# A change to a kernel

A Trainium2 kernel in raw Bass. Each change is traced through the code before it is run; then its result is given, and at the end why.

## The inputs

The reference program's inputs, by name, type and shape:

~~~text
L0_attn_x: float32 [4, 1024, 128]
L0_attn_qkv_w: float32 [128, 384]
L0_attn_qkv_b: float32 [384]
L0_attn_out_w: float32 [128, 128]
L0_attn_out_b: float32 [128]
L0_ffn_router_w: float32 [8, 128]
L0_ffn_rg: float32 [8, 128, 512]
L0_ffn_ru: float32 [8, 128, 512]
L0_ffn_rd: float32 [8, 512, 128]
L0_ffn_sg: float32 [128, 1024]
L0_ffn_su: float32 [128, 1024]
L0_ffn_sd: float32 [1024, 128]
L1_attn_ln_gamma: float32 [128]
L1_attn_ln_beta: float32 [128]
L1_attn_Wq: float32 [128, 128]
L1_attn_bq: float32 [128]
L1_attn_Wk: float32 [128, 128]
L1_attn_bk: float32 [128]
L1_attn_Wv: float32 [128, 128]
L1_attn_bv: float32 [128]
L1_attn_Wo: float32 [128, 128]
L1_attn_bo: float32 [128]
L1_attn_mu: float32 [1, 1, 1, 1]
L1_ffn_wqkv: float32 [2, 128, 1536]
L1_ffn_q_scale: float32 [2, 64]
L1_ffn_k_scale: float32 [2, 64]
L1_ffn_wo: float32 [2, 512, 128]
L1_ffn_ln_g: float32 [2, 128]
L1_ffn_ln_b: float32 [2, 128]
L1_ffn_w1: float32 [2, 128, 682]
L1_ffn_b1: float32 [2, 682]
L1_ffn_w2: float32 [2, 341, 128]
L1_ffn_b2: float32 [2, 128]
L2_attn_g: float32 [1]
L2_attn_uv_w: float32 [640, 128]
L2_attn_gamma: float32 [2, 128]
L2_attn_beta: float32 [2, 128]
L2_attn_w_rel: float32 [255]
L2_attn_o_w: float32 [128, 256]
L2_attn_res_scale: float32 [128]
L2_ffn_router_w: float32 [8, 128]
L2_ffn_wg: float32 [8, 128, 512]
L2_ffn_wu: float32 [8, 128, 512]
L2_ffn_wd: float32 [8, 512, 128]
L3_attn_Wq: float32 [128, 128]
L3_attn_Wk: float32 [128, 128]
L3_attn_Wv: float32 [128, 128]
L3_attn_Wb: float32 [16, 128]
L3_attn_Wo: float32 [128, 128]
L3_attn_conv_q: float32 [128, 4]
L3_attn_conv_k: float32 [128, 4]
L3_attn_conv_v: float32 [128, 4]
L3_attn_o_norm_w: float32 [8]
L3_ffn_W1: float32 [128, 512]
L3_ffn_b1: float32 [512]
L3_ffn_quantum_phases: float32 [512]
L3_ffn_quantum_weights_real: float32 [512]
L3_ffn_quantum_weights_imag: float32 [512]
L3_ffn_W2: float32 [512, 128]
L3_ffn_b2: float32 [128]
~~~

## The kernel

This version passes the check below. Parts that the changes do not touch are left out, as marked.

~~~python
from contextlib import ExitStack
import numpy as np
import concourse.bass as bass
from concourse import mybir
F32 = mybir.dt.float32
BF16 = mybir.dt.bfloat16
I32 = mybir.dt.int32
ALU = mybir.AluOpType
ACT = mybir.ActivationFunctionType
AX = mybir.AxisListType.X
NT = 4096
NC = 32
NB = 4
T = 1024
# ... lines 15 to 21 left out
    def up(self, key=None, by=1):
        self.n += by
        self.at[key] = self.n
        return self.sem, by
class Rehearsal:
    def then_inc(self, sem, by):
        return self
# ... lines 29 to 36 left out
    def wait_ge(self, signal, key=LAST):
        if key is LAST:
            count = signal.n
        else:
            count = signal.at[key] if self.real else signal.at.get(key, 0)
        if self.met.get(signal, 0) < count:
            self.met[signal] = count
            if self.real:
                self.op.wait_ge(signal.sem, count)
# ... lines 46 to 48 left out
    def take(self, e, bank, key, *until):
        for signal, event in self.until.get(bank, ()):
            e.wait_ge(signal, event)
        self.until[bank] = until
        self.of[key] = bank
        return bank
class Ring:
    def __init__(self, *banks):
        self.b, self.i = banks, 0
    def next(self):
        b = self.b[self.i % len(self.b)]
        self.i += 1
        return b
# ... lines 62 to 108 left out
def program(nc, a, out):
    ctx = ExitStack()
    with ctx:
        core = Core(nc, ctx)
        sb, dram, stage, sig = core.sb, core.dram, core.stage, core.sig
        PS = ctx.enter_context(nc.psum_tensor("PS", [128, 8, 512], F32))
        PM, PV, SC = sig("pe_products"), sig("pe_weighted"), sig("pe_scores")
        AC, PW = sig("act_done"), sig("act_weights")
        DV, DG = sig("dve_done"), sig("dve_gated")
        PO = sig("pool_done")
# ... lines 119 to 128 left out
        def take(e, bank, key, *until):
            return core.banks.take(e, bank, key, *until)
        def bank(key):
            return core.banks.of[key]
# ... lines 133 to 163 left out
        def turn_pe(e, src, tag, ring, wait, evac, n=NC):
# ... lines 165 to 170 left out
        def turn_act(e, dst, tag, n=NC):
            for j in range(1, n // 4, 2):
                e.wait_ge(PM, (tag, "turn", j))
                e.op.copy(dst[:, 512 * j:512 * j + 512], PS[:, bank((tag, "turn", j)), :]).then_inc(
                    *AC.up((tag, "turned", j)))
        def turn_dve(e, dst, tag, n=NC):
            for j in range(0, n // 4, 2):
                e.wait_ge(PM, (tag, "turn", j))
                e.op.tensor_copy(dst[:, 512 * j:512 * j + 512], PS[:, bank((tag, "turn", j)), :]).then_inc(
# ... lines 180 to 183 left out
                e.op.tensor_scalar(dst[:, 512 * j:512 * j + 512], PS[:, bank((tag, "turn", j)), :], scale, bias,
                                   ALU.mult, ALU.add).then_inc(*DV.up((tag, "turned", j)))
# ... lines 186 to 216 left out
        def attention(first, wq, wk, wv, bq, bk, bvb, wo, extra, load, row, mix=None):
            with ExitStack() as c:
# ... lines 219 to 335 left out
                def pe(e):
# ... lines 337 to 353 left out
                    for what, *i in order():
# ... lines 355 to 438 left out
                        elif what == "proj":
# ... lines 440 to 444 left out
                            t.then_inc(*PM.up(("proj", b, j)))
                def act(e):
# ... lines 447 to 451 left out
                    for what, *i in order():
# ... lines 453 to 482 left out
                        elif what == "evac" and first:
# ... lines 484 to 487 left out
                            e.op.copy(OS[:], PS[:, PVB, :]).then_inc(*AC.up(("os", p)))
                def dve(e):
                    def then():
                        e.wait_ge(DV)
                        return e.op
# ... lines 493 to 503 left out
                    for what, *i in order():
# ... lines 505 to 569 left out
                        elif what == "divide":
# ... lines 571 to 577 left out
                            for side in range(2):
                                h = 8 * side + p % 8
                                e.op.tensor_tensor(
                                    ATT[:, :, 8 * h:8 * h + 8].rearrange("p (f c) d -> p f c d", f=2),
                                    view[:, side, :, :, 0:8],
                                    rc[:, side].unsqueeze(3).broadcast_to([128, 2, 4, 8]), ALU.mult).then_inc(
                                    *DV.up(("att", p)))
                        elif what == "turn":
                            b, j = i
                            e.wait_ge(PM, ("turn", b, j))
                            if j:
                                e.wait_ge(PM, ("proj", b, 0))
                            elif b:
                                e.wait_ge(PM, ("proj", b - 1, 1))
                            e.op.tensor_copy(ATT_T[:], PS[:, MISC, :]).then_inc(*DV.up(("turn", b, j)))
                        elif what == "proj":
                            b, j = i
                            xo = X[:, 8 * b + 4 * j:8 * b + 4 * j + 4, :]
                            e.wait_ge(PM, ("proj", b, j))
# ... lines 597 to 600 left out
                            e.op.tensor_tensor(xo, rows4(MISC), xo, ALU.add).then_inc(*DV.up(("proj", b, j)))
# ... lines 602 to 604 left out
                def pool(e):
                    def then():
                        e.wait_ge(PO)
                        return e.op
# ... lines 609 to 616 left out
                    for what, *i in order():
# ... lines 618 to 626 left out
                        elif what == "split":
                            b, qi, hf = i
                            pt = part[hf]
                            e.wait_ge(DV, ("qk", b, qi, hf, NX - 1))
# ... lines 631 to 643 left out
                def sp(e):
                    if load:
                        load(e)
                    if first:
                        e.wait_ge(DV, "ones")
                        for x in Kx:
                            for lo in (KP, 64 + KP):
                                e.op.dma_start(x[lo:lo + 2, :, :].rearrange("p h (a n) -> p (h a) n", a=2),
                                               part[0][0][0:2, :].unsqueeze(1).broadcast_to([2, 8, 512])).then_inc(
                                    *ONES.up("ones", 16))
                    for what, *i in order():
# ... lines 655 to 660 left out
                        elif what == "fetch":
# ... lines 662 to 665 left out
                            if u > 1:
                                e.wait_ge(SC, ("unit", u - 2))
# ... lines 668 to 676 left out
                        elif what == "send":
# ... lines 678 to 682 left out
                            if p > 7:
                                e.wait_ge(SC, ("unit", p // 4 - 2))
# ... lines 685 to 701 left out
        class Mixture:
# ... lines 703 to 716 left out
            def zeros(self, e):
                e.wait_ge(PO, "zero")
                e.op.dma_start(GX[0:SLOTS].rearrange("(n p) f -> p n f", p=128),
                               self.zero[:].unsqueeze(1).broadcast_to([128, SLOTS // 128, 128])).then_inc(
# ... lines 721 to 778 left out
            def route_dve(self, e):
# ... lines 780 to 784 left out
                def then():
                    e.wait_ge(DV)
                    return e.op
# ... lines 788 to 848 left out
                else:
                    TH, TC, GE, best = self.TH, self.TC, self.GE, self.best
                    thb = TH[:].bitcast(F32).unsqueeze(1).broadcast_to([128, NC, 8])
                    then().memset(TH[:], 0).then_inc(*DV.up())
                    for bit in range(28, -1, -2):
                        e.wait_ge(DV)
                        for k in range(3):
                            e.op.tensor_scalar(TC[:, k, :], TH[:], (k + 1) << bit, None, ALU.bitwise_or).then_inc(
                                *DV.up())
                        e.wait_ge(DV)
                        for k in range(3):
                            e.op.tensor_tensor(
                                GE[:, k, :, :], W[:],
                                TC[:, k, :].bitcast(F32).unsqueeze(1).broadcast_to([128, NC, 8]), ALU.is_ge).then_inc(
# ... lines 863 to 867 left out
                        e.op.scalar_tensor_tensor(
                            out=cnt[:], in0=PS[:, 3, 0:24].rearrange("p (k e) -> p k e", k=3), scalar=float(CAP),
                            in1=TC[:].bitcast(F32), op0=ALU.is_ge, op1=ALU.mult).then_inc(*DV.up())
# ... lines 871 to 941 left out
            def experts(self, also_pool=None, also_sp=None):
                ws, WE, slots, YE = self.ws, self.WE, self.slots, self.YE
                with ExitStack() as c:
# ... lines 945 to 980 left out
                    def pe(e):
                        pairs = Ring(0, 2)
                        for what, x in order():
# ... lines 984 to 990 left out
                            elif what == "up":
                                e.wait_ge(DV, ("flip", x))
                                e.wait_ge(WE[x % slots], x)
                                for f in range(4):
                                    for i in range(2):
                                        b = take(e, pairs.next(), ("gu"[i], x, f), (DV if i else AC, (x, f)))
# ... lines 997 to 1011 left out
                    def act(e):
                        for what, x in order():
                            if what == "up":
                                for f in range(4):
                                    n, b = 4 * x + f, bank(("g", x, f))
# ... lines 1017 to 1021 left out
                            elif what == "down":
# ... lines 1023 to 1025 left out
                                e.op.copy(YE[x % 2][:], PS[:, 6:8, :].rearrange("p a n -> p (a n)")[:, 0:640]
                                          ).then_inc(*AC.up(("down", x)))
                    def dve(e):
                        for what, x in order():
# ... lines 1030 to 1035 left out
                            elif what == "up":
                                for f in range(4):
                                    b = bank(("u", x, f))
# ... lines 1039 to 1046 left out
        def shared_expert(mix, sg, su, sd, load):
            nf = 8
            with ExitStack() as c:
# ... lines 1050 to 1063 left out
                def pe(e):
                    ring, ring2 = Ring(0, 1, 2, 4, 5), Ring(6, 7)
                    steps = mix.route_pe(e)
                    next(steps)
                    e.wait_ge(SH)
                    for what, j, f in order():
                        if what == "up":
                            xs = XT[:, 512 * j:512 * j + 512]
                            fs = slice(f * 128, (f + 1) * 128)
                            b = take(e, ring.next(), ("g", j, f), (AC, (j, f)))
                            e.op.matmul(PS[:, b, :], sg[:, fs], xs, start=True, stop=True).then_inc(
                                *PM.up(("g", j, f)))
                            b = take(e, ring.next(), ("u", j, f), (DV, (j, f)))
                            e.op.matmul(PS[:, b, :], su[:, fs], xs, start=True, stop=True).then_inc(
                                *PM.up(("u", j, f)))
                        elif what == "sums":
                            next(steps, None)
                        elif what == "down":
                            b = take(e, ring2.next(), ("d", j), (DV, ("x", j)))
# ... lines 1083 to 1089 left out
                def act(e):
                    mix.route_act(e)
                    for what, j, f in order():
                        if what == "up":
# ... lines 1094 to 1097 left out
                            e.op.activation(SG[i % 4][:], PS[:, bank(("g", j, f)), :], ACT.Silu).then_inc(
                                *AC.up((j, f)))
                def dve(e):
                    steps = mix.route_dve(e)
                    for what, j, f in order():
                        if what == "route":
                            next(steps, None)
                        elif what == "up":
# ... lines 1106 to 1109 left out
                            e.op.tensor_tensor(H[j % 2][:, f, :], SG[(nf * j + f) % 4][:],
                                               PS[:, bank(("u", j, f)), :], ALU.mult).then_inc(*DV.up((j, f)))
                        elif what == "down":
                            e.wait_ge(PM, ("d", j))
                            xo = chunk4(X, j)
                            e.op.tensor_tensor(xo, rows4(bank(("d", j))), xo, ALU.add).then_inc(*DV.up(("x", j)))
# ... lines 1116 to 1119 left out
        def norm_twice(gb, load):
            with ExitStack() as c:
# ... lines 1122 to 1128 left out
                def act(e):
                    e.wait_ge(DV, "var")
                    e.op.activation(rs[:], rs[:], ACT.Sqrt).then_inc(*AC.up("root"))
# ... lines 1132 to 1140 left out
                def dve(e):
                    def then():
                        e.wait_ge(DV)
                        return e.op
# ... lines 1145 to 1147 left out
                    e.wait_ge(AC, "root")
# ... lines 1149 to 1171 left out
        def shifted_act(e, dst, tag):
            for j in range(8):
                e.wait_ge(PM, (tag, "s", j))
                e.op.copy(dst[0:64, 512 * j:512 * j + 512], PS[0:64, j, :]).then_inc(*AC.up((tag, "s", j)))
# ... lines 1176 to 1183 left out
        def local_attention(l):
            Y, HT = XN, XT
            QKB, VB, SB = 0, 2, 3
            W1 = sig("local_w1_in")
            MOVED = [sig(f"values_moved{i}") for i in range(3)]
            with ExitStack() as c:
# ... lines 1190 to 1194 left out
                TC = sb([128, 8, 2, 64], c=c)
# ... lines 1196 to 1201 left out
                QK = [sb([128, 1024], c=c) for _ in range(2)]
                SQ = [sb([128, 1024], c=c) for _ in range(2)]
                SN = [sb([128, 1024], c=c) for _ in range(2)]
                R = [sb([128, 32], c=c) for _ in range(3)]
                T1 = [sb([128, 1024], c=c) for _ in range(3)]
# ... lines 1207 to 1209 left out
                PT = [sb([128, 8, 128], c=c) for _ in range(2)]
# ... lines 1211 to 1213 left out
                def rounds(*steps):
                    for r in range(NC + 6):
                        for what, lag in steps:
                            n = r - lag
                            if what == "turn":
                                if n % 4 == 0 and n < NC - 4:
                                    yield what, n // 4 + 1
                            elif 0 <= n < NC:
                                yield what, n
                def lengths(n):
                    return R[n // 2 % 3][:, 16 * (n % 2):16 * (n % 2) + 16]
# ... lines 1225 to 1230 left out
                def sp(e):
                    e.op.dma_start(wqkv[:], a["L1_ffn_wqkv"][l]).then_inc(*W1.up("w", 16))
                    e.op.dma_start(xp[:], a["xpos"]).then_inc(*LD.up("w", 16))
                    for i, nme in enumerate(("q", "k")):
                        e.op.dma_start(sc[:, i, :],
                                       a[f"L1_ffn_{nme}_scale"][l].unsqueeze(0).broadcast_to([128, 64])).then_inc(
# ... lines 1237 to 1240 left out
                    for n in range(NC):
                        e.wait_ge(AC, ("v", n))
                        if n > 2:
                            e.wait_ge(PM, ("pv", n - 3))
# ... lines 1245 to 1248 left out
                def pe(e):
                    ring = Ring(5, 6, 7)
                    def turn(j):
                        b = take(e, ring.next(), ("turn", j), (AC, ("turn", j)), (DV, ("turn", j)))
                        for k in range(4):
                            t = e.op.transpose(PS[:, b, k * 128:(k + 1) * 128], Y[:, 4 * j + k, :], ident[:])
                        t.then_inc(*PM.up(("turn", j)))
                    def turned(n):
                        e.wait_ge(AC, ("turn", n // 4))
# ... lines 1258 to 1272 stand in the diff
                        elif what == "v":
                            turned(n)
                            take(e, VB, ("v", n), (AC, ("v", n)))
                            e.op.matmul(PS[:, VB, :], HT[:, 128 * n:128 * n + 128], wqkv[:, 1024:1536], start=True,
                                        stop=True).then_inc(*PM.up(("v", n)))
# ... lines 1278 to 1284 stand in the diff
                                                       ident[:])
                                t.then_inc(*PM.up(("qkT", n, o)))
                        elif what == "scores":
                            for u in range(2):
                                take(e, SB + u, ("s", n, u), (AC, ("exp", n, 6 + u)))
# ... lines 1290 to 1298 left out
                                    t = e.op.matmul(
                                        PS[64 * x:64 * x + 64, SB + h % 2, 128 * (h // 2):128 * (h // 2) + 128],
                                        QT[i][g:g + 64, h // 2, 64 * x:64 * x + 64], keys(n, g, h // 2, x),
                                        start=False, stop=h > 5)
                            t.then_inc(*PM.up(("s", n)))
# ... lines 1304 to 1310 stand in the diff
                                t.then_inc(*PM.up(("pT", n, u)))
                        elif what == "pv":
                            b = take(e, ring.next(), ("pv", n), (AC, ("oT", n)))
# ... lines 1314 to 1320 stand in the diff
                                            t = e.op.matmul(
                                                PS[64 * (h % 2):64 * (h % 2) + 64, b,
                                                   128 * k + 64 * x:128 * k + 64 * x + 64],
                                                (V[n % NV] if x else VA[n % 3])[:, 64 * h:64 * h + 64],
                                                PT[i][:, h, 64 * x:64 * x + 64], start=True, stop=True)
                            t.then_inc(*PM.up(("pv", n)))
                        elif what == "out":
                            b = take(e, ring.next(), ("out", n), (DV, ("y", n)))
# ... lines 1329 to 1332 left out
                                                stop=k == 3)
                            t.then_inc(*PM.up(("out", n)))
                def act(e):
                    def turn(j):
                        e.wait_ge(PM, ("turn", j))
# ... lines 1338 to 1345 stand in the diff
                        elif what == "proj":
# ... lines 1347 to 1357 stand in the diff
                            if n >= NV:
                                e.wait_ge(PM, ("pv", n - NV + 1))
                            e.op.copy(V[n % NV][:], PS[:, VB, :]).then_inc(*AC.up(("v", n)))
                        elif what == "root":
                            if n % 2:
                                r = R[n // 2 % 3]
                                e.wait_ge(DV, ("sum", n))
                                e.op.activation(r[:], r[:], ACT.Sqrt).then_inc(*AC.up(("root", n // 2)))
                        elif what == "qkT":
                            e.wait_ge(PM, ("qkT", n, 0))
                            if n > 1:
                                e.wait_ge(PM, ("s", n - 2))
                            e.op.copy(QT[i][:].rearrange("p k n -> p (k n)"), PS[:, bank(("qkT", n, 0)), :]).then_inc(
                                *AC.up(("qT", n)))
                        elif what == "scores":
                            e.wait_ge(DV, ("max", n))
                            if n > 1:
                                e.wait_ge(PM, ("pT", n - 2, 1))
                            for h in (0, 2, 4, 6, 1, 3, 5, 7):
# ... lines 1377 to 1388 stand in the diff
                                e.wait_ge(PM, ("out", n - 2))
                            e.op.copy(OT[i][:].rearrange("p k n -> p (k n)"), PS[:, bank(("pv", n)), :]).then_inc(
                                *AC.up(("oT", n)))
                def dve(e):
                    def then():
                        e.wait_ge(DV)
                        return e.op
                    def turn(j):
                        m = 511 if j % 2 else 512
                        e.wait_ge(PM, ("turn", j))
                        e.op.tensor_copy(HT[64:128, 512 * j + 1:512 * j + 1 + m],
                                         PS[64:128, bank(("turn", j)), 0:m]).then_inc(*DV.up(("turn", j)))
# ... lines 1401 to 1406 left out
                    for i, f in ((0, 8.0), (1, 1.0)):
                        for lo in (0, 32):
                            row = sc[:, i, lo:lo + 32].unsqueeze(1).broadcast_to([128, 8, 32])
# ... lines 1410 to 1412 left out
                            e.op.scalar_tensor_tensor(out=TC[:, :, i, lo:lo + 32], in0=xp[:, i, 0], scalar=f, in1=row,
                                                      op0=ALU.mult, op1=ALU.mult).then_inc(*DV.up())
                    for m in range(2):
                        for lo, at in ((0, (64, 0)), (64, (64, 128))):
                            for w in range(2):
                                e.op.tensor_copy(
                                    BB[lo:lo + 64, m, :, 64 * w:64 * w + 64],
# ... lines 1420 to 1458 stand in the diff
                                e.wait_ge(PM, ("s", n - 7))
                            e.op.tensor_copy(KT[:, :, 7 - n % 8, :, :],
                                             PS[:, bank(("qkT", n, 1)), :].rearrange("p (k w n) -> p k w n", k=4, w=2)
                                             ).then_inc(*DV.up(("kT", n)))
                        elif what == "scores":
# ... lines 1464 to 1468 left out
                                PS[:, SB:SB + 2, :].rearrange("p b (a n) -> p b a n", a=4), AX, ALU.max).then_inc(
                                *DV.up())
                            then().scalar_tensor_tensor(out=mx[i][:], in0=mx[i][:], scalar=-1.0, in1=lengths(n)[:, 0:8],
                                                        op0=ALU.mult, op1=ALU.mult).then_inc(*DV.up(("max", n)))
                        elif what == "share":
# ... lines 1474 to 1491 stand in the diff
                            sn = SN[i][:].rearrange("p (k h d) -> p k h d", k=2, h=8)
                            e.wait_ge(AC, ("qk", n))
                            if n > 1:
                                e.wait_ge(DV, ("rot", n - 2))
                            for lo in (0, 32):
                                e.op.tensor_tensor(
# ... lines 1498 to 1504 stand in the diff
                stage(pe=pe, act=act, dve=dve, pool=pool, sp=sp)
        def local_ffn(l):
            Y, HT = XN, XT
            with ExitStack() as c:
# ... lines 1509 to 1517 left out
                def col(v):
                    return v.unsqueeze(1)
                def sp(e):
                    e.op.dma_start(w1[:], a["L1_ffn_w1"][l]).then_inc(*LD.up("w", 16))
                    e.op.dma_start(b2[:], a["L1_ffn_b2"][l].unsqueeze(0).broadcast_to([128, 128])).then_inc(
# ... lines 1523 to 1539 left out
                def pe(e):
# ... lines 1541 to 1549 left out
                    ring, ring2 = Ring(*range(6)), Ring(6, 7)
                    e.wait_ge(LD, "w")
                    for what, j, k in order():
                        if what == "up":
# ... lines 1554 to 1558 left out
                            ba, bg = ring.next(), ring.next()
# ... lines 1560 to 1565 left out
                        else:
                            b = take(e, ring2.next(), ("d", j), (DV, ("y", j)))
# ... lines 1568 to 1574 left out
                def act(e):
# ... lines 1576 to 1579 left out
                    for what, j, k in order():
                        if what == "up":
# ... lines 1582 to 1585 left out
                            e.op.activation(SG[k][0:n, :], PS[0:n, bank(("g", j, k)), :], ACT.Gelu,
                                            bias=b1[0:n, 3 + k:4 + k]).then_inc(*AC.up((j, k)))
                def dve(e):
# ... lines 1589 to 1598 left out
                    for what, j, k in order():
                        if what == "up":
# ... lines 1601 to 1605 left out
                            e.op.scalar_tensor_tensor(
                                out=H[j % 2][0:n, k, :], in0=PS[0:n, bank(("a", j, k)), :], scalar=b1[0:n, k:k + 1],
                                in1=SG[k][0:n, :], op0=ALU.add, op1=ALU.mult).then_inc(*DV.up((j, k)))
                        else:
                            yo = chunk4(Y, j)
                            e.wait_ge(PM, ("d", j))
                            e.op.tensor_tensor(yo, rows4(bank(("d", j))), yo, ALU.add).then_inc(*DV.up(("y", j)))
                stage(pe=pe, act=act, dve=dve, sp=sp)
        def layer_two():
            sc = 128.0 ** -0.5
            with ExitStack() as c:
# ... lines 1617 to 1628 left out
                with ExitStack() as c1:
                    XS = sb([128, NC, 128], c=c1)
                    sv, cc = sb([128, NC], c=c1), sb([128, NC], c=c1)
                    def sp(e):
                        e.op.dma_start(gg[:], a["L2_attn_g"].unsqueeze(0).broadcast_to([128, 1])).then_inc(
                            *LD.up("g", 16))
                        mix.consts(e)
                        for t, src in ((w, a["L2w"]), (gam, a["L2g"]), (rope, a["rope2"].rearrange("k p t -> p k t")),
                                       (w254, a["L2_attn_w_rel"][254:255].unsqueeze(0).broadcast_to([128, 1])),
                                       (wr, a["L2r2"]), (ow, a["L2o"]),
                                       (res, a["L2_attn_res_scale"].unsqueeze(0).broadcast_to([128, 128]))):
                            e.op.dma_start(t[:], src).then_inc(*GC.up("w", 16))
                    def pe(e):
                        ring = Ring(*range(8))
# ... lines 1643 to 1647 left out
                        turn_pe(e, XN, "xn", ring, rows("xn"), alternate)
                        turn_pe(e, XS, "xs", ring, rows("xs"), alternate)
                    def act(e):
                        e.wait_ge(DV, "var")
                        e.op.activation(rs[:], rs[:], ACT.Sqrt).then_inc(*AC.up("root"))
# ... lines 1653 to 1664 left out
                    def dve(e):
                        def then():
                            e.wait_ge(DV)
                            return e.op
# ... lines 1669 to 1671 left out
                        e.wait_ge(AC, "root")
# ... lines 1673 to 1692 left out
                def unit(bs):
                    route = bs[0] == 0
                    last = bs[-1]
                    with ExitStack() as c1:
# ... lines 1697 to 1769 left out
                        def pe(e):
                            ring = Ring(0, 1, 2) if route else Ring(0, 1, 2, 3)
# ... lines 1772 to 1775 left out
                            for what, b, jb in order():
# ... lines 1777 to 1801 left out
                                elif what == "apply":
                                    e.wait_ge(AC, ("square", b, jb))
# ... lines 1804 to 1822 left out
                        def act(e):
                            for what, b, jb in order():
                                if what in ("base", "u"):
# ... lines 1826 to 1830 left out
                                    for x in range(2):
                                        for hf in range(2):
                                            e.wait_ge(PM, (what, b, x, hf))
                                            e.op.activation(dst[x][:, 512 * hf:512 * hf + 512],
                                                            PS[:, bank((what, b, x, hf)), :], ACT.Silu).then_inc(
# ... lines 1836 to 1845 left out
                                elif what == "score":
# ... lines 1847 to 1861 left out
                                    e.op.activation(kr[:], kr[:], ACT.Square).then_inc(*AC.up(("square", b, jb)))
                        def dve(e):
                            def then():
                                e.wait_ge(DV)
                                return e.op
# ... lines 1867 to 1870 left out
                            for what, b, jb in order():
# ... lines 1872 to 1904 left out
                                elif what == "out":
                                    if route:
                                        e.wait_ge(PO, ("res", 2 * b + 1))
                                    for j in range(2):
                                        e.wait_ge(PM, ("out", b, j))
                                        xo = X[:, 8 * b + 4 * j:8 * b + 4 * j + 4, :]
                                        then().tensor_tensor(xo, rows4(bank(("out", b, j))), xo, ALU.add).then_inc(
# ... lines 1912 to 1921 left out
        def delta_net():
            C = 4
            NG = T // C
# ... lines 1925 to 1927 left out
            with ExitStack() as c:
# ... lines 1929 to 1937 left out
                with ExitStack() as c1:
# ... lines 1939 to 1946 left out
                    PR, NH, SQ = XNf[:, 0:6 * NG], XNf[:, 2 * T:3 * T], XNf[:, 3 * T:4 * T]
# ... lines 1948 to 1955 left out
                    def pair(b):
                        return PS[:, b:b + 2, :].rearrange("p a n -> p (a n)")
                    def sp(e):
                        e.op.dma_start(w, a["L3w"]).then_inc(*LD.up("w", 16))
                        e.op.dma_start(cv[:], a["L3c"]).then_inc(*LD.up("w", 16))
                        for n, (k, b) in enumerate(work):
# ... lines 1962 to 1976 left out
                            if n == 7:
                                e.wait_ge(DV, "root")
# ... lines 1979 to 1989 left out
                        for m in range(2):
                            for bb in range(NB):
                                e.op.dma_start(EQ[halves(bb, m)], SQ[32 * bb:32 * bb + 16]).then_inc(
                                    *QI.up("squares", 16))
                    def pe(e):
# ... lines 1995 to 1999 left out
                        def squares(n):
                            k, b = work[n]
                            e.wait_ge(AC, ("square", n))
# ... lines 2003 to 2039 left out
                    def act(e):
# ... lines 2041 to 2045 left out
                        for n, (k, b) in enumerate(work):
# ... lines 2047 to 2049 left out
                            if n > 2:
                                e.wait_ge(FT[n % 3], n - 3)
                                if work[n - 3][0] == 1:
                                    e.wait_ge(DV, ("products", n - 3))
                                    e.wait_ge(AC, ("square", n - 3))
                            e.op.activation(SP[:, n % 3, :].rearrange("p (c n) -> p c n", c=C),
                                            pair(2 * (n % 2)).rearrange("p (n c) -> p c n", c=C), ACT.Silu).then_inc(
                                *AC.up(("silu", n)))
                            if k < 2:
# ... lines 2059 to 2061 left out
                                e.op.activation(SQ, SP[:, n % 3, :], ACT.Square).then_inc(*AC.up(("square", n)))
                            if n == 4:
# ... lines 2064 to 2067 left out
                                e.op.activation(NH, pair(4), ACT.Sqrt).then_inc(*AC.up("sqrt"))
                            if n == 8:
                                e.wait_ge(PM, "beta")
                                e.wait_ge(GI, "gram")
                                e.op.activation(BG[:].rearrange("p (c n) -> p c n", c=C),
                                                pair(6).rearrange("p (n c) -> p c n", c=C), ACT.Sigmoid).then_inc(
                                    *AC.up("beta"))
                    def dve(e):
                        def then():
                            e.wait_ge(DV)
                            return e.op
# ... lines 2079 to 2116 left out
                        then().reciprocal(NH, NH).then_inc(*DV.up("root"))
                        e.wait_ge(PM, ("n2", 7))
                        then().tensor_scalar(SQ, pair(4), 1e-12, 8e-6, ALU.max, ALU.mult).then_inc(*DV.up("squares"))
                        rk = RK[:].rearrange("p (c n) -> p c n", c=C)
                        bl = BL[:].rearrange("p (c n) -> p c n", c=C)
                        e.wait_ge(KI, "root")
# ... lines 2123 to 2139 left out
                        e.op.tensor_tensor(WV[:, 8:12].rearrange("p d c n -> p d (c n)"),
                                           WV[:, 8:12].rearrange("p d c n -> p d (c n)"),
                                           BL[:].unsqueeze(1).broadcast_to([128, 4, T]), ALU.mult).then_inc(*DV.up())
# ... lines 2143 to 2174 left out
                def sp(e):
                    for m in range(2):
                        e.op.dma_start(wo[64 * m:64 * m + 64], a["L3o"].rearrange("(x m d) f -> m x d f", m=2, d=4)[m]
                                       ).then_inc(*LD.up("w", 16))
                        e.op.dma_start(nw[64 * m:64 * m + 64], a["L3_attn_o_norm_w"][4 * m:4 * m + 4].unsqueeze(
                            0).broadcast_to([16, 4]).unsqueeze(2)).then_inc(*LD.up("w", 16))
                    for h in range(2):
                        e.wait_ge(DV, ("out", h))
                        if h:
                            e.wait_ge(PM, ("proj", 0, NB - 1))
# ... lines 2185 to 2188 left out
                def pe(e):
                    e.wait_ge(DV, "pairs")
                    def sums(g):
                        e.wait_ge(AC, ("square", g))
# ... lines 2193 to 2197 left out
                    for g in range(NGR + 1):
# ... lines 2199 to 2201 left out
                        for what, h, b in after(g):
                            if what == "proj":
# ... lines 2204 to 2209 left out
                                t.then_inc(*PM.up(("proj", h, b)))
                        if 1 < g < NGR:
                            sums(g - 2)
                def act(e):
                    def lay(g):
# ... lines 2215 to 2217 left out
                        e.op.copy(NS[i][:], WV[:, 0:8, :, ns].rearrange("p d c n -> p n c d")).then_inc(
                            *AC.up(("nw", g)))
                        e.op.copy(UP[i][:, :, :, :, 8], WV[:, 8:12, :, ns].rearrange("p m c n -> p n m c")).then_inc(
                            *AC.up(("v", g)))
                        e.op.copy(KS[i][:], KL[:, :, :, ns].rearrange("p d c n -> p n d c")).then_inc(
                            *AC.up(("k", g)))
                    def square(g):
# ... lines 2225 to 2227 left out
                        e.op.activation(SO[g % 2][:], WV[:, 8:12, :, G * g:G * g + G], ACT.Square).then_inc(
                            *AC.up(("square", g)))
                    lay(0)
                    for g in range(NGR + 1):
# ... lines 2232 to 2234 left out
                        for what, h, b in after(g):
                            if what == "norm":
                                e.wait_ge(DV, ("mean", h))
                                rs_ = RS[:, :, HALF * h:HALF * h + HALF]
                                e.op.activation(rs_, rs_, ACT.Sqrt).then_inc(*AC.up(("root", h)))
# ... lines 2240 to 2252 left out
                def dve(e):
                    def then():
                        e.wait_ge(DV)
                        return e.op
# ... lines 2257 to 2262 left out
                    def norm(h):
# ... lines 2264 to 2268 left out
                        e.wait_ge(AC, ("root", h))
# ... lines 2270 to 2305 left out
                def behind(e, g, norm):
                    for what, h, b in after(g):
                        if what == "norm":
                            norm(h)
                        else:
                            xo = X[:, 8 * b + 4 * h:8 * b + 4 * h + 4, :]
                            e.wait_ge(PM, ("proj", h, b))
                            e.op.tensor_tensor(xo, rows4(6 + b % 2), xo, ALU.add).then_inc(*DV.up(("x", h, b)))
                def pool(e):
                    def then():
                        e.wait_ge(PO)
                        return e.op
# ... lines 2318 to 2336 left out
        def phase_ffn():
# ... lines 2338 to 2344 left out
            with ExitStack() as c:
# ... lines 2346 to 2362 left out
                def sp(e):
# ... lines 2364 to 2370 left out
                    e.op.dma_start(b2[:], a["L3_ffn_b2"].unsqueeze(0).broadcast_to([128, 128])).then_inc(
# ... lines 2372 to 2377 left out
                def pe(e):
                    ring, ring2 = Ring(0, 2, 4), Ring(6, 7)
# ... lines 2380 to 2400 left out
                def act(e):
# ... lines 2402 to 2406 left out
                    e.op.activation(co[:], co[:], ACT.Sin).then_inc(*AC.up("cos"))
                    for what, n in order():
# ... lines 2409 to 2417 left out
                        elif what == "tail":
                            e.wait_ge(DV, ("part", n))
                            e.op.activation(Wt[n % 3][:], Wt[n % 3][:], ACT.Sin, scale=-2 * np.pi * (1 - 1.2e-7)
                                            ).then_inc(*AC.up(("sin", n)))
# ... lines 2422 to 2427 left out
                def dve(e):
                    def then():
                        e.wait_ge(DV)
                        return e.op
# ... lines 2432 to 2441 left out
                    then().tensor_scalar(wb[:], wb[:], TURN, None, ALU.mult).then_inc(*DV.up("turn"))
# ... lines 2443 to 2445 left out
                    e.wait_ge(AC, "cos")
# ... lines 2447 to 2452 left out
                    for what, n in order():
# ... lines 2454 to 2458 left out
                        elif what == "tail":
                            b = bank(("h", n))
                            j = n // 2
                            e.wait_ge(AC, ("sin", n))
# ... lines 2463 to 2469 left out
                        elif what == "down":
# ... lines 2471 to 2473 left out
                            e.op.tensor_tensor(xo, rows4(bank(("d", n))), xo, ALU.add).then_inc(*DV.up(("x", n)))
# ... lines 2475 to 2625 left out
~~~

## The check

Each version is built for the chip and then run in the instruction-level simulator with its race detector on. The run must end, and the outputs must be finite and agree with the reference within bounds. A version can fail by a data race, a semaphore race, a deadlock, NaN or inf, wrong values, a read of memory that it has not written, or a refusal by the build. The simulator fills memory that was never written with NaN and refuses most reads of bytes that still belong to an earlier tile.

## Change 1, to the kernel above

~~~diff
--- before.py
+++ after.py
@@ -1258,15 +1258,15 @@
                         e.wait_ge(DV, ("turn", n // 4))
                     turn(0)
                     e.wait_ge(W1, "w")
-                    for what, n in rounds(("scores", 4), ("pT", 5), ("v", 0), ("qkT", 3), ("pv", 5), ("proj", 0),
-                                          ("turn", 0), ("out", 5)):
+                    for what, n in rounds(("scores", 4), ("v", 0), ("pT", 5), ("out", 6), ("pv", 5), ("qkT", 3),
+                                          ("turn", 0), ("proj", 0)):
                         i = n % 2
                         if what == "turn":
                             turn(n)
                         elif what == "proj":
                             turned(n)
                             for j in range(2):
-                                take(e, QKB + j, ("proj", n, j), (AC, ("qk", n)))
+                                take(e, QKB + j, ("proj", n, j), (DV, ("rot", n)))
                                 t = e.op.matmul(PS[:, QKB + j, :], HT[:, 128 * n:128 * n + 128],
                                                 wqkv[:, 512 * j:512 * j + 512], start=True, stop=True)
                             t.then_inc(*PM.up(("proj", n)))
@@ -1278,7 +1278,7 @@
                         elif what == "qkT":
                             for o in range(2):
                                 b = take(e, ring.next(), ("qkT", n, o), (DV, ("kT", n)) if o else (AC, ("qT", n)))
-                                e.wait_ge(DV, ("unit", n))
+                                e.wait_ge(PO, ("unit", n))
                                 for k in range(4):
                                     t = e.op.transpose(PS[:, b, 128 * k:128 * k + 128],
                                                        T1[n % 3][:, 512 * o + 128 * k:512 * o + 128 * k + 128],
@@ -1304,7 +1304,7 @@
                         elif what == "pT":
                             e.wait_ge(PO, ("p", n))
                             for u in range(2):
-                                b = take(e, ring.next(), ("pT", n, u), (AC if u else DV, ("pT", n, u)))
+                                b = take(e, ring.next(), ("pT", n, u), (DV, ("pT", n, u)))
                                 for k in range(4):
                                     t = e.op.transpose(PS[:, b, 128 * k:128 * k + 128], PB[i][:, 4 * u + k, :],
                                                        ident[:])
@@ -1314,7 +1314,7 @@
                             e.wait_ge(MOVED[n % 3], n)
                             e.wait_ge(AC, ("v", n))
                             for u in range(2):
-                                e.wait_ge(AC if u else DV, ("pT", n, u))
+                                e.wait_ge(DV, ("pT", n, u))
                                 for k in range(2 * u, 2 * u + 2):
                                     for x in range(2):
                                         for h in (2 * k, 2 * k + 1):
@@ -1338,8 +1338,8 @@
                         e.op.copy(HT[0:64, 512 * j:512 * j + 512], PS[0:64, bank(("turn", j)), :]).then_inc(
                             *AC.up(("turn", j)))
                     turn(0)
-                    for what, n in rounds(("proj", 1), ("pT", 5), ("scores", 4), ("qkT", 3), ("pv", 5), ("v", 0),
-                                          ("turn", 0), ("root", 1)):
+                    for what, n in rounds(("proj", 1), ("root", 2), ("scores", 4), ("qkT", 3), ("pv", 5), ("v", 0),
+                                          ("turn", 0)):
                         i = n % 2
                         if what == "turn":
                             turn(n)
@@ -1347,11 +1347,7 @@
                             pair = PS[:, QKB:QKB + 2, :].rearrange("p a n -> p (a n)")
                             e.wait_ge(PM, ("proj", n))
                             if n > 1:
-                                e.wait_ge(DV, ("sum", n - 2))
-                            e.op.activation(SQ[i][:], pair, ACT.Square).then_inc(*AC.up(("sq", n)))
-                            if n > 1:
-                                e.wait_ge(DV, ("cos", n - 2))
-                                e.wait_ge(PO, ("sin", n - 2))
+                                e.wait_ge(PO, ("square", n - 2))
                             e.op.copy(QK[i][:], pair).then_inc(*AC.up(("qk", n)))
                         elif what == "v":
                             e.wait_ge(PM, ("v", n))
@@ -1377,12 +1373,6 @@
                                 e.op.activation(PB[i][:, h, :], PS[:, SB + h % 2, 128 * (h // 2):128 * (h // 2) + 128],
                                                 ACT.Exp, bias=mx[i][:, h:h + 1], scale=lengths(n)[:, h:h + 1],
                                                 accum_out=su[i][:, h:h + 1]).then_inc(*AC.up(("exp", n, h)))
-                        elif what == "pT":
-                            e.wait_ge(PM, ("pT", n, 1))
-                            if n > 1:
-                                e.wait_ge(PM, ("pv", n - 2))
-                            e.op.copy(PT[i][:, 4:8, :].rearrange("p h n -> p (h n)"),
-                                      PS[:, bank(("pT", n, 1)), :]).then_inc(*AC.up(("pT", n, 1)))
                         elif what == "pv":
                             e.wait_ge(PM, ("pv", n))
                             if n > 1:
@@ -1420,39 +1410,34 @@
                                     band[lo:lo + 64, m, at[w]:at[w] + 64].unsqueeze(1).broadcast_to([64, 4, 64])
                                 ).then_inc(*DV.up("masks"))
                     e.wait_ge(DV)
-                    for what, n in rounds(("unit", 3), ("y", 6), ("sum", 1), ("scores", 4), ("pT", 5), ("cos", 1),
-                                          ("qkT", 3), ("share", 4), ("add", 1), ("turn", 0)):
+                    for what, n in rounds(("scores", 4), ("lengths", 3), ("pT", 5), ("y", 6), ("cos", 1), ("add", 1),
+                                          ("qkT", 3), ("share", 4), ("turn", 0), ("sum", 1)):
                         i = n % 2
                         if what == "turn":
                             turn(n)
                         elif what == "sum":
-                            e.wait_ge(AC, ("sq", n))
+                            e.wait_ge(PO, ("square", n))
                             if n > 5:
                                 e.wait_ge(AC, ("exp", n - 5 - i, 7))
                             e.op.tensor_reduce(lengths(n), SQ[i][:].rearrange("p (h d) -> p h d", h=16), AX,
                                                ALU.add).then_inc(*DV.up(("sum", n)))
                         elif what == "cos":
+                            pair = PS[:, QKB:QKB + 2, :].rearrange("p k (h d) -> p k h d", h=8)
                             e.wait_ge(AC, ("qk", n))
+                            e.op.tensor_tensor(pair, pair, TC[:, n % 8, :, :].unsqueeze(2).broadcast_to([128, 2, 8, 64]),
+                                               ALU.mult).then_inc(*DV.up())
+                        elif what == "add":
+                            e.wait_ge(PO, ("sin", n))
                             if n > 2:
                                 e.wait_ge(PM, ("qkT", n - 3, 1))
-                            e.op.tensor_tensor(
-                                T1[n % 3][:].rearrange("p (k h d) -> p k h d", k=2, h=8),
-                                QK[i][:].rearrange("p (k h d) -> p k h d", k=2, h=8),
-                                TC[:, n % 8, :, :].unsqueeze(2).broadcast_to([128, 2, 8, 64]), ALU.mult).then_inc(
-                                *DV.up(("cos", n)))
-                        elif what == "add":
-                            e.wait_ge(PO, ("sin", n))
-                            then().tensor_tensor(T1[n % 3][:], T1[n % 3][:], SN[i][:], ALU.add).then_inc(
-                                *DV.up(("rot", n)))
-                        elif what == "unit":
+                            then().tensor_tensor(T1[n % 3][:], PS[:, QKB:QKB + 2, :].rearrange("p k n -> p (k n)"),
+                                                 SN[i][:], ALU.add).then_inc(*DV.up(("rot", n)))
+                        elif what == "lengths":
                             if n % 2 == 0:
                                 r = R[n // 2 % 3]
                                 e.wait_ge(AC, ("root", n // 2))
                                 e.op.tensor_scalar(r[:], r[:], 1e-12, None, ALU.max).then_inc(*DV.up())
                                 then().reciprocal(r[:], r[:]).then_inc(*DV.up(("lengths", n // 2)))
-                            k3 = T1[n % 3][:, 512:1024].rearrange("p (h d) -> p h d", h=8)
-                            then().tensor_tensor(k3, k3, lengths(n)[:, 8:16].unsqueeze(2).broadcast_to([128, 8, 64]),
-                                                 ALU.mult).then_inc(*DV.up(("unit", n)))
                         elif what == "qkT":
                             e.wait_ge(PM, ("qkT", n, 1))
                             if n > 6:
@@ -1474,18 +1459,19 @@
                             e.wait_ge(AC, ("exp", n, 7))
                             e.op.reciprocal(su[i][:], su[i][:]).then_inc(*DV.up(("share", n)))
                         elif what == "pT":
-                            e.wait_ge(PM, ("pT", n, 0))
-                            if n > 1:
-                                e.wait_ge(PM, ("pv", n - 2))
-                            e.op.tensor_copy(PT[i][:, 0:4, :].rearrange("p h n -> p (h n)"),
-                                             PS[:, bank(("pT", n, 0)), :]).then_inc(*DV.up(("pT", n, 0)))
+                            for u in range(2):
+                                e.wait_ge(PM, ("pT", n, u))
+                                if n > 1:
+                                    e.wait_ge(PM, ("pv", n - 2))
+                                e.op.tensor_copy(PT[i][:, 4 * u:4 * u + 4, :].rearrange("p h n -> p (h n)"),
+                                                 PS[:, bank(("pT", n, u)), :]).then_inc(*DV.up(("pT", n, u)))
                         elif what == "y":
                             e.wait_ge(PM, ("out", n))
                             e.op.tensor_tensor(Y[:, n, :], PS[:, bank(("out", n)), 0:128], Y[:, n, :],
                                                ALU.add).then_inc(*DV.up(("y", n)))
                 def pool(e):
                     e.wait_ge(DV, "sines")
-                    for what, n in rounds(("sin", 1), ("share", 4)):
+                    for what, n in rounds(("sin", 1), ("unit", 3), ("square", 1), ("share", 4)):
                         i = n % 2
                         if what == "sin":
                             x = QK[i][:].rearrange("p (k h d) -> p k h d", k=2, h=8)
@@ -1498,7 +1484,17 @@
                                     sn[:, :, :, lo:lo + 32], x[:, :, :, 32 - lo:64 - lo],
                                     TS[:, n % 8, :, lo:lo + 32].unsqueeze(2).broadcast_to([128, 2, 8, 32]),
                                     ALU.mult).then_inc(*PO.up(("sin", n)))
-                        else:
+                        elif what == "unit":
+                            k3 = T1[n % 3][:, 512:1024].rearrange("p (h d) -> p h d", h=8)
+                            e.wait_ge(DV, ("lengths", n // 2))
+                            e.wait_ge(DV, ("rot", n))
+                            e.op.tensor_tensor(k3, k3, lengths(n)[:, 8:16].unsqueeze(2).broadcast_to([128, 8, 64]),
+                                               ALU.mult).then_inc(*PO.up(("unit", n)))
+                        elif what == "square":
+                            if n > 1:
+                                e.wait_ge(DV, ("sum", n - 2))
+                            e.op.tensor_tensor(SQ[i][:], QK[i][:], QK[i][:], ALU.mult).then_inc(*PO.up(("square", n)))
+                        elif what == "share":
                             e.wait_ge(DV, ("share", n))
                             e.op.tensor_tensor(PB[i][:], PB[i][:], su[i][:].unsqueeze(2).broadcast_to([128, 8, 128]),
                                                ALU.mult).then_inc(*PO.up(("p", n)))
~~~

### Trace

1. Hunks in order.
- PE order becomes scores(4), v(0), pT(5), out(6), pv(5), qkT(3), turn, proj(0). Banks QKB (0, 1) are held until `(DV, ("rot", n))`.
- PE's qkT waits for PO `("unit", n)`. Both pT banks are released by DV, and pv waits for DV twice.
- ACT order becomes proj(1), root(2), scores, qkT, pv, v, turn. Its Square and its pT copy are gone, and the copy to `QK[i]` waits for PO `("square", n-2)`.
- DVE has a new order. cos works in place in PSUM banks 0 and 1, add writes `T1`, lengths loses the k scaling, and pT does both halves.
- Pool gains unit (`T1`, `R`) and square (`SQ`).

2. Range of the lags. `rounds` runs r = 0..37. `("out", 6)` reaches n = 31 at r = 37, so no item is dropped. Root at lag 2 reaches 31 at r = 33.

3. Can PE reuse banks 0 and 1 while ACT or DVE still reads them? proj(n) takes both after rot(n-1). rot is the add, issued after `then()` waited for cos, and cos waited for AC `("qk", n)`. The copy, the in-place product and the add are a chain, so the one event covers all three. ACT and DVE never meet in these banks either, because cos starts after the copy has completed.

4. Is the in-place cos legal? The output and in0 are PSUM fp32 `[128, 2, 8, 64]`, and in1 is TC in SBUF, broadcast to the same shape. That is one PSUM tensor input, and the Trainium skill's PSUM page allows VectorE one such input and 4-byte writes. add has one PSUM input and SN in SBUF. The next proj matmul has `start=True`, so the stored product cannot leak into it. All the new Pool operands (T1, R, SQ, QK) are SBUF.

5. T1. add(n) writes `T1[n % 3]` after PM `("qkT", n-3, 1)`. That transpose waited for PO unit(n-3), so it also covers Pool's in-place write. unit(n) waits for rot(n). For n = 0, 1, 2 no earlier user exists. The q half needs rot(n) too, and unit(n) implies it before PE reads.

6. QK and SQ. ACT overwrites `QK[n % 2]` after square(n-2). Pool issues sin(n-2) before square(n-2), and PO counts every increment, so that count includes both sin instructions. cos no longer reads QK. square(n) has no AC wait of its own, but sin(n), earlier in the same Pool round, waited for AC qk(n). SQ is rewritten after sum(n-2), and sum(n) waits for square(n). SN keeps its rot(n-2) wait.

7. R. sum(n) writes `R[n // 2 % 3]`. For n = 6 it waits for exp(1, 7), and for n = 7 also exp(1, 7); both last users, pair 0 and 1, are done. Pool's unit(1) is a new reader. exp(1) follows max(1), s(1), the key copy and PM qkT(1), which waited for unit(1), provided that the hidden scores waits cover the key copy. Even apart from that, DVE's qkT(1) waited for PM qkT(1, 1) in DVE round 4, before sum(6) in round 7. So this closes on printed lines.

8. Timing of lengths. For n = 0 DVE's lengths comes in round 3 and needs root(0). ACT issues it for n = 1 in round 3, after sum(1), which DVE issued at the end of round 2. ACT's round 3 begins with proj(2), which needs PE's proj(2) from round 2. max(0) in DVE round 4 comes after lengths. For the last pair, n = 30: lengths in round 33, root for 31 in ACT round 33, sum(31) in DVE round 32. Pool's unit(31) is in round 34.

9. Is there a cycle inside one round, r = 20? PE scores(16) needs exp(15) and the copies of qkT(16), all from round 19. v(20) needs AC v(19). pT(15) needs PO p(15), from Pool round 19. out(14) needs oT(14), from ACT round 19. pv(15) needs DVE pT(15) of round 20. DVE gets there after max(16), with s(16) issued. Pool first does sin(19), needing qk(19), which ACT does first in its round with PE's proj(19) already issued. proj(20) needs rot(19). DVE reaches it after pT(15) and y(14), and PM out(14) was issued earlier in PE's round. sum(19) then needs square(19), behind unit(17) on Pool, which depends only on earlier DVE work. No cycle.

10. Ring 5, 6, 7 in that round. A steady round takes pT0, pT1, out, pv, q0, q1. The owners to release are pv, q0, q1 of the prior round, then this round's pT0, pT1, out. pv waits for DV pT(15, 0), which it needs anyway. q1 waits for y(14), and DVE places y before cos and before its own qkT, so it does not wait on q1. Where a turn is added, it takes pv's bank and waits for oT(15). ACT reaches that after scores(16) and qkT(17), and PE has issued both products. The following pT0 and pT1 then wait for q0 and q1, and out waits for both turn copies, from the previous round.

11. First trips. turn(0) takes 5, and turn(1) in round 0 takes 6. Round 3: q0 takes 7, q1 takes 5 after the turn(0) copies. Round 4: q0 takes 6, q1 takes 7, turn(2) takes 5 after kT(0). Round 5: pT(0) takes 6 and 7, pv(0) takes 5 after turn(2) was copied in round 4, qkT(2) takes 6 and 7 after DVE's pT. Round 37: out(31) follows pT0, pT1, out, pv and waits for pT(31, 1), long done.

12. Moved PT, PB, OT and V accesses. DVE writes both PT halves after PM pv(n-2) and increments one event per half; pv reads each half after its own event. ACT's exp still waits for pT(n-2, 1) before reusing PB and su; that transpose followed Pool's share. OT is rewritten after out(n-2), issued in PE round n+4, while oT(n) is in round n+5. In V, ACT's v(n) waits for pv(n-NV+1). NV's value is left out, but v(n+1) preceded pv on PE in the old order as well, so the move of v adds no wait that pv must clear. mx is rewritten after s(n), whose take waited for exp(n-1, 7).

13. Values. Square on Pool uses the copied q and k, the same numbers as before rotation. cos plus sin is the same sum, and k is scaled by the same reciprocal. Names "square" and "unit" in PO are raised in this stage before any non-negative read. No new buffer is allocated.

14. Weighing. No fault was found in the printed code. The riskiest access is DVE's in-place product in banks 0 and 1, shared with ACT's copy and PE's next projection. It is closed by `e.wait_ge(AC, ("qk", n))` before it and `(DV, ("rot", n))` in the take. The residual doubt sits in left-out waits. The forecast is a pass.

Verdict before the run: it passes the check (chance of passing: 88 in 100).

### Result

The version passed the check. It also gave the right result on a Trainium2 chip.

## Why change 1 passed

A near version deadlocked:

~~~text
DeadlockException: Deadlock detected!
simulate(): machine quiescent with 63 timeline(s) still parked — deadlock:
  core 0 I-21303: parked on SemWait { wait: SyncWait { sync_type: semaphore, id: 105, ant_name: Some("dve_done"), wait_mode: sem_ge_imm, wait_value: Some(1447), wait_reg: None }, receive_overhead_ns: 29 }
  core 0 I-23365: parked on SemWait { wait: SyncWait { sync_type: semaphore, id: 100, ant_name: Some("pe_products"), wait_mode: sem_ge_imm, wait_value: Some(974), wait_reg: None }, receive_overhead_ns: 4 }
[cut]
~~~

From that version to this one:

~~~diff
--- before.py
+++ after.py
@@ -1411,6 +1411,6 @@
                                 ).then_inc(*DV.up("masks"))
                     e.wait_ge(DV)
-                    for what, n in rounds(("scores", 4), ("lengths", 3), ("pT", 5), ("cos", 1), ("add", 1),
-                                          ("qkT", 3), ("share", 4), ("y", 6), ("turn", 0), ("sum", 1)):
+                    for what, n in rounds(("scores", 4), ("lengths", 3), ("pT", 5), ("y", 6), ("cos", 1), ("add", 1),
+                                          ("qkT", 3), ("share", 4), ("turn", 0), ("sum", 1)):
                         i = n % 2
                         if what == "turn":
~~~

The tightest place is PE's three-bank ring, `Ring(5, 6, 7)`. In a full round PE takes banks for both pT halves, out, pv and both halves of qkT. The second qkT half therefore always reuses out's bank, three takes earlier, and waits for its release, `(DV, ("y", n))`. DVE's qkT item waits for `("qkT", n, 1)`, which PE raises only after that take. So DVE must do y before its own qkT. `("y", 6)` stands before `("qkT", 3)` in the new order, and `("out", 6)` precedes `("qkT", 3)` on PE.

The near version put y after qkT and share. The loop closes in round 6, the first with an out: PE's second half for item 3 needs y(0), while DVE waits for that half before y(0).

The message fits: one instruction is parked on "dve_done" at 1447 and another on "pe_products" at 974. The first is likely PE's take; the message names neither line, and the counts cannot be rebuilt with lines left out. The deciding rule comes from the code: `take` waits for the previous owner's release, and each engine's list fixes its program order.

The old DVE order also had y before qkT. The in-place PSUM product is held by the wait for `("qk", n)` and the release on `("rot", n)`.

The trace in hindsight. The forecast was right. Step 10 decided it: "q1 waits for y(14), and DVE places y before cos and before its own qkT" is exactly the line that the near version lacks. Step 11's banks recount correctly; the next round gives out(0) bank 7 and the second half of qkT(3) bank 7 again. 

Step 14 ranked the in-place product as riskiest, while the near run shows the y order to be the tight one; step 10 had closed it. Step 12 rested on the unprinted NV, and step 7 touched hidden scores waits but then closed on printed ones. The result settles the left-out-wait doubt for the checker, and the chip run gave the right result.

To carry over. When a change reorders per-engine item lists around a shared PSUM ring, list the takes of one full round, find whose release each take needs, and check that the releasing engine reaches it before waiting for the product of that take.
